# A change to a kernel

A Trainium2 kernel in raw Bass. Each change is traced through the code before it is run; then its result is given, and at the end why.

## The inputs

From the reference program:

~~~python
kernel_name = 'mk_adj_preln_d2_adj_r2_aa3cb6'
~~~

The reference program's inputs, by name, type and shape:

~~~text
x: float32 [128, 128, 128]
adj: float32 [128, 128]
L0_gnn_W1: float32 [128, 128]
L0_gnn_b1: float32 [128]
L0_gnn_W2: float32 [128, 128]
L0_gnn_b2: float32 [128]
L1_gnn_Wg0: float32 [128, 128]
L1_gnn_bg0: float32 [128]
L1_gnn_Wg1: float32 [128, 128]
L1_gnn_bg1: float32 [128]
L1_gnn_Wih: float32 [4, 512, 128]
L1_gnn_Whh: float32 [4, 512, 128]
L1_gnn_bih: float32 [4, 512]
L1_gnn_bhh: float32 [4, 512]
~~~

## The kernel

This version passes the check below. Parts that the changes do not touch are left out, as marked.

~~~python
from contextlib import ExitStack
import concourse.bass as bass
from concourse import mybir
F32 = mybir.dt.float32
ALU = mybir.AluOpType
ACT = mybir.ActivationFunctionType
AX_X = mybir.AxisListType.X
N = 128
F = 32
LEAF = 16
LEVELS = 4
SPLITS = [[64], [32, 96], [16, 48, 80, 112]]
LANES = 2 * LEVELS
QR_SWEEPS = 16
DEFLATE = 8.0 * 2.0 ** -24
QR_EPS2 = (2.0 ** -24) ** 2
TINY = 1e-30
QR_PER = 97
RAYLEIGH_CLIP = 1e-5
REGULAR = 1e-12
REFINES = 2
BATCH, D = 128, 128
GB = 4
STREAMS = 4
ROUNDS = BATCH // (GB * STREAMS)
GW = GB * D
SKIPS = 4
LN_EPS = 1e-5
GATE_I, GATE_F, GATE_G, GATE_O = range(4)
HALF = GW // 2
CELLS = [(1, 0, 0, GB // 2), (1, 0, GB // 2, GB // 2)] + [(p, j, 0, GB) for p in range(2, SKIPS + 1) for j in range(p)]
class Tally:
    def __init__(self, sem, base=0):
        self.sem, self.base, self.n = sem, base, 0
    def did(self, ins):
        ins.then_inc(self.sem, 1)
        self.n += 1
    def last(self, eng):
        eng.wait_ge(self.sem, self.base + self.n)
def build(nc, t_in, out):
    with ExitStack() as ctx:
        def sb(name, shape, dt=F32):
            return ctx.enter_context(nc.sbuf_tensor(name, shape, dt))
        def sem(name):
            return ctx.enter_context(nc.semaphore(name))
        banks = [ctx.enter_context(nc.psum_tensor(f"bank{i}", [128, 512], F32)) for i in range(8)]
        adj = sb("adj", [N, N])
        ident = sb("ident", [N, N + 1])
        ones = sb("ones", [N, N])
        below = sb("below", [N, N + 1])
        iota_f = sb("iota_f", [N, N])
        iota_p = sb("iota_p", [N, 1])
        grid = sb("grid", [N, F])
        Lap = sb("Lap", [N, N])
        A = sb("A", [N, N])
        uB = sb("uB", [N, N])
        u_c = sb("u_c", [N, 1])
        wB = sb("wB", [N, N])
        sc = sb("sc", [N, 64])
        scp = sb("scp", [N, 64])
        Um = sb("Um", [N, N])
        hB = sb("hB", [N, N])
        eB = sb("eB", [N, N])
        dB = sb("dB", [N, N])
        m = [sb(f"m{i}", [N, N]) for i in range(10)]
        PV = sb("PV", [N, N * F])
        RC = sb("RC", [N, N * LANES])
        NE = sb("NE", [N, N * LANES])
        BIG = sb("BIG", [N, N * F])
        leaf = sb("leaf", [N, 8 * LEAF + 64])
        leaf3 = sb("leaf3", [N, 10 * LEAF])
        leaf2 = sb("leaf2", [N, 7 * LEAF])
        U = sb("U", [N, N])
        UT = sb("UT", [N, N])
        QT = sb("QT", [N, N])
        cnt = sb("cnt", [N, F])
        XG = sb("XG", [N, F])
        r32 = sb("r32", [N, F])
        D4 = sb("D4", [N, LEVELS, N])
        EV = sb("EV", [N, LEVELS, N])
        E4 = sb("E4", [N, LEVELS, N])
        wrow = sb("wrow", [N, 6, N])
        V4 = sb("V4", [N, LEVELS, N])
        lam4 = sb("lam4", [N, LEVELS])
        X = sb("X", [N, BATCH, D])
        stats = sb("stats", [N, BATCH, 6])
        ln = sb("ln", [N, 4, BATCH])
        wT = sb("wT", [N, 2, SKIPS, 4 * D])
        adjT = sb("adjT", [N, N])
        bias_nat = sb("bias_nat", [4 * SKIPS, 2, D])
        bias = sb("bias", [N, 4 * SKIPS])
        W1, W2, Wg0, Wg1 = sb("W1", [N, D]), sb("W2", [N, D]), sb("Wg0", [N, D]), sb("Wg1", [N, D])
        b1 = sb("b1", [N, 1])
        b2B, bg0B, bg1B = sb("b2B", [N, D]), sb("bg0B", [N, D]), sb("bg1B", [N, D])
        G0 = sb("G0", [N, N])
        spare = sb("spare", [N, 16 * GW])
        w_nat = spare[:, 0:2 * SKIPS * 4 * D].rearrange("n (c p g h) -> n c p g h", c=2, p=SKIPS, g=4)
        x_in = sem("x_in")
        weights_in = sem("weights_in")
# ... lines 100 to 107 left out
        def per_stream(name):
            return [sem(f"{name}{i}") for i in range(STREAMS)]
        h_ready, agg_ready, agg_kept, hid_ready, relu_ready = map(per_stream, ("h", "agg", "aggk", "hid", "relu"))
        out_ready, out_kept, back_ready, x1_ready = map(per_stream, ("o", "ok", "back", "x1"))
# ... lines 112 to 116 left out
        PARTS = sum(2 for _, j, _, _ in CELLS if j)
        adj_in = sem("adj_in")
        consts = sem("consts")
        v_ = sem("v_")
        hv = sem("hv")
        x_ready = sem("x_ready")
        xb_ready = sem("xb_ready")
        s2_ready = sem("s2_ready")
# ... lines 125 to 127 left out
        p_ready = sem("p_ready")
        a_ready = sem("a_ready")
        leaf_ready = sem("leaf_ready")
        leaf_sign = sem("leaf_sign")
# ... lines 132 to 141 left out
        STEPS = N - 1
# ... lines 143 to 149 left out
        pi, rho, w16, we, y16, ey, c16, gam, ne16, neg16 = (leaf3[:, c * LEAF:(c + 1) * LEAF] for c in range(10))
        pieces = [BIG[:, c * GW:(c + 1) * GW] for c in range(8)] + [PV[:, c * GW:(c + 1) * GW] for c in range(8)] \
            + [spare[:, c * GW:(c + 1) * GW] for c in range(16)]
        gI, gF, gG, gO, cS, HS, tS, hS = ([pieces[STREAMS * c + i] for i in range(STREAMS)] for c in range(8))
        hs, mixS, linS, yS, zS = gI, gF, gG, gO, cS
        def batches(v):
            return v.rearrange("p (b t) -> p b t", b=GB)
        bank = [[banks[2 * i + c % 2][:] for c in range(4)] for i in range(STREAMS)]
        def gate(i, q, T):
            return banks[2 * i + (q in (GATE_F, GATE_O))][:, HALF * (q in (GATE_G, GATE_O)):][:, 0:T]
        x_dram = t_in["x"].rearrange("b n d -> n b d")
        out_dram = out.rearrange("b n d -> n b d")
        X_CHUNKS = 4
        @block.sync
        def _(sp):
            sp.dma_start(adj[:], t_in["adj"]).then_inc(adj_in, 16)
            for c in range(X_CHUNKS):
                r = slice(c * BATCH // X_CHUNKS, (c + 1) * BATCH // X_CHUNKS)
                sp.dma_start(X[:, r, :], x_dram[:, r, :]).then_inc(x_in, 16)
            for c, name in enumerate(("L1_gnn_Wih", "L1_gnn_Whh")):
# ... lines 170 to 185 left out
        def _(pool):
# ... lines 187 to 203 left out
            S = lambda i, n=1: sg[:, i:i + n]
            PAR, NEG1, HALF, T0, R_, P_, SIG, OG = 0, 2, 4, 10, 12, 14, 16, 18
            q = Tally(pool_q)
            def op(ins):
                q.did(ins)
                q.last(pool)
# ... lines 210 to 213 left out
            TT = nc.gpsimd.tensor_tensor
            TS = nc.gpsimd.tensor_scalar
            with nc.gpsimd.Fori(0, QR_SWEEPS) as k:
                pool.sem_clear(pool_q)
                q = Tally(pool_q)
                def op(ins):
                    q.did(ins)
                    q.last(pool)
# ... lines 222 to 278 left out
        def _(act):
            act.wait_ge(rs_in, 1)
            nc.scalar.activation(m[5][:], m[4][:], ACT.Sqrt).then_inc(rs_out, 1)
            for k in range(STEPS):
                act.wait_ge(s2_ready, k + 1)
                nc.scalar.activation(sc[:, 0:1], banks[5][:, 0:1], ACT.Sqrt).then_inc(sigma_ready, 1)
                act.wait_ge(u_ready, k + 1)
                nc.scalar.activation(Um[:, k:k + 1], u_c[:], ACT.Copy).then_inc(um_kept, 1)
            for c in range(2 * SKIPS):
                act.wait_ge(w_turned, c + 1)
                nc.scalar.activation(wT[:, c // SKIPS, c % SKIPS, :], banks[c % 2][:], ACT.Copy).then_inc(w_kept, 1)
            act.wait_ge(small_turned, 1)
            nc.scalar.activation(adjT[:], banks[0][:, 0:N], ACT.Copy).then_inc(w_kept, 1)
            nc.scalar.activation(bias[:], banks[0][:, N:N + 4 * SKIPS], ACT.Copy).then_inc(w_kept, 1)
            act.wait_ge(small_turned, 2)
            nc.scalar.activation(G0[:], banks[1][:, 0:N], ACT.Copy).then_inc(w_kept, 1)
            act.wait_ge(ln_var, 1)
            nc.scalar.activation(ln[:, 2, :], ln[:, 1, :], ACT.Sqrt).then_inc(ln_dev, 1)
            act.wait_ge(rs_in, 2)
            nc.scalar.activation(sc[:, 24:28], sc[:, 20:24], ACT.Sqrt).then_inc(rs_out, 1)
            def batch(it, i, b):
                return it * (STREAMS * GB) + (i * GB + b)
            def normalize(it, i, done):
                for b in range(GB):
                    at = bass.ds(batch(it, i, b), 1)
                    last = nc.scalar.activation(hs[i][:, b * D:(b + 1) * D],
                                                X[:, at, :].rearrange("p b d -> p (b d)"), ACT.Relu,
                                                bias=ln[:, 3, at], scale=ln[:, 2, at])
                last.then_inc(done, 1)
# ... lines 308 to 318 left out
            with nc.scalar.Fori(0, ROUNDS) as it:
# ... lines 320 to 327 left out
                for c, (p, j, _, nb) in enumerate(CELLS):
                    T = nb * (N // p)
# ... lines 330 to 341 left out
        B = [b[:, 0:N] for b in banks]
        M = [x[:] for x in m]
        @block.tensor
        def _(pe):
            n = [0]
            def mms(*jobs):
                n[0] += 1
                pe.wait_ge(to_pe, n[0])
                for j in jobs:
                    if len(j) == 2:
                        last = nc.tensor.transpose(j[0], j[1], ident[:, 0:N])
                    else:
                        last = nc.tensor.matmul(j[0], j[1], j[2], start=True, stop=True)
                last.then_inc(from_pe, 1)
            def householder(k):
                pe.wait_ge(x_ready, k + 1)
                nc.tensor.matmul(banks[5][:, 0:1], ident[:, N:N + 1].to_broadcast([N, N]), ident[:, N:N + 1],
                                 start=True, stop=True).then_inc(s2_ready, 1)
                nc.tensor.matmul(B[0], ident[:, N:N + 1].to_broadcast([N, N]), ident[:, 0:N],
                                 start=True, stop=True).then_inc(xb_ready, 1)
                pe.wait_ge(u_ready, k + 1)
                pe.wait_ge(a_ready, k + 1)
                nc.tensor.matmul(banks[2][:, 0:1], A[:], u_c[:], start=True, stop=True)
                nc.tensor.matmul(B[1], u_c[:].to_broadcast([N, N]), A[:],
                                 start=True, stop=True).then_inc(p_ready, 1)
# ... lines 367 to 394 left out
            K = 4 * SKIPS
# ... lines 396 to 398 left out
            pe.wait_ge(w_kept, 2 * SKIPS + 2)
            nc.tensor.matmul(banks[1][:, 0:N], bg0B[:], adjT[:], start=True, stop=True).then_inc(small_turned, 1)
            for f in range(F):
                pe.wait_ge(stv, f + 1)
                ins = nc.tensor.matmul(banks[6][:, 0:1], BIG[:, f * N:(f + 1) * N], ones[:, 0:1],
                                       start=(f == 0), stop=(f == F - 1))
            ins.then_inc(from_pe, 1)
            mms((B[3], V4[:, 0, :]), (banks[6][:, 0:1], sc[:, 30:31].to_broadcast([N, N]), ones[:, 0:1]))
            mms((B[3], M[1], QT[:]), (B[4], QT[:], M[1]), (banks[5][:, 0:1], QT[:], sc[:, 31:32]))
# ... lines 408 to 434 left out
            with nc.tensor.Fori(0, ROUNDS) as it:
# ... lines 436 to 457 left out
                for c, (p, j, b0, nb) in enumerate(CELLS):
                    W = N // p
                    for i in range(STREAMS):
                        if c == 0:
                            pe.wait_ge(H_ready[i], it + 1)
                        else:
                            pe.wait_ge(hidden_ready[i], it * len(CELLS) + c)
                        xt = batches(HS[i])[:, b0:b0 + nb, j:(W - 1) * p + j + 1:p]
                        for q in (GATE_I, GATE_G, GATE_F, GATE_O):
                            if q == GATE_F and j == 0:
                                continue
                            dst = gate(i, q, nb * W)
                            r = slice(q * D, (q + 1) * D)
                            last = nc.tensor.matmul(dst, wT[:, 0, p - 1, r], xt, start=True, stop=(j == 0))
                            if j:
# ... lines 473 to 475 left out
                for i in range(STREAMS):
                    pe.wait_ge(hidden_ready[i], it * len(CELLS) + len(CELLS))
                    for b in range(GB):
                        last = nc.tensor.transpose(bank[i][0][:, b * D:(b + 1) * D], HS[i][:, b * N:(b + 1) * N],
                                                   ident[:, 0:N])
                    last.then_inc(turned_ready[i], 1)
        @block.vector
        def _(dve):
            t = Tally(v_)
            V = nc.vector
            asked, answered = [0], [0]
            def op(ins):
                t.did(ins)
                t.last(dve)
            def ask(ins):
                ins.then_inc(to_pe, 1)
                asked[0] += 1
                answered[0] += 1
                dve.wait_ge(from_pe, answered[0])
            def S(i, n=1):
                return sc[:, i:i + n]
            def total(dst, a, b, alu=ALU.add, junk=None):
                op(V.tensor_tensor_reduce(out=(m[9][:] if junk is None else junk), in0=a, in1=b, scale=1.0, scalar=0.0,
                                          op0=ALU.mult, op1=alu, accum_out=dst))
            I = ident[:, 0:N]
            op(V.memset(sc[:], 0.0))
            op(V.memset(eB[:], 0.0))
            op(V.memset(hB[:], 0.0))
            op(V.memset(Um[:], 0.0))
            dve.wait_ge(adj_in, 16)
            dve.wait_ge(consts, 7)
            op(V.tensor_reduce(S(1), adj[:], AX_X, ALU.add))
            total(S(2), adj[:], I)
            op(V.tensor_tensor(S(3), S(1), S(2), ALU.subtract))
            ask(V.scalar_tensor_tensor(out=M[0], in0=I, scalar=S(3), in1=adj[:], op0=ALU.mult, op1=ALU.add))
            op(V.tensor_copy(M[1], B[3]))
            op(V.tensor_scalar(M[3], M[1], 0.0, None, ALU.is_gt))
            V.tensor_scalar(M[4], M[1], TINY, None, ALU.max).then_inc(rs_in, 1)
            dve.wait_ge(rs_in, 1)
            dve.wait_ge(rs_out, 1)
            op(V.reciprocal(M[5], M[5]))
            op(V.tensor_tensor(M[2], M[5], M[5], ALU.mult))
            op(V.tensor_tensor(M[2], M[2], M[4], ALU.mult))
            op(V.tensor_scalar(M[2], M[2], -0.5, 1.5, ALU.mult, ALU.add))
            op(V.tensor_tensor(M[2], M[2], M[5], ALU.mult))
            op(V.tensor_tensor(M[4], M[2], M[3], ALU.mult))
            total(S(7), M[4], I)
            op(V.tensor_tensor(M[5], M[1], I, ALU.mult))
            op(V.tensor_tensor(M[5], M[5], adj[:], ALU.subtract))
            ask(V.scalar_tensor_tensor(out=M[6], in0=M[5], scalar=S(7), in1=M[4], op0=ALU.mult, op1=ALU.mult))
            op(V.tensor_tensor(Lap[:], M[6], B[3], ALU.add))
            op(V.tensor_scalar(Lap[:], Lap[:], 0.5, None, ALU.mult))
            op(V.tensor_tensor(ident[:, N:N + 1], Lap[:, 0:1], below[:, 0:1], ALU.mult))
            V.tensor_copy(A[:], Lap[:]).then_inc(a_ready, 1)
            V.tensor_copy(sc[:, 40:41], sc[:, 1:2]).then_inc(x_ready, 1)
            HV = 14
            SS, DEN, G_, K2, NHU, NHW, WC, TX = 10, 11, 12, 13, 14, 15, 16, 17
            def householder(k, base):
                h = Tally(hv, base)
                def op(ins):
                    h.did(ins)
                    h.last(dve)
                nxt = slice(k + 1, k + 2)
                dve.wait_ge(xb_ready, k + 1)
                dve.wait_ge(a_ready, k + 1)
                op(V.tensor_copy(uB[:], B[0]))
                op(V.tensor_scalar(S(SS), uB[:, nxt], 0.0, 2.0, ALU.is_ge, ALU.mult))
                dve.wait_ge(sigma_ready, k + 1)
                op(V.tensor_scalar(S(SS), S(SS), 1.0, S(0), ALU.subtract, ALU.mult))
                if k:
                    dve.wait_ge(um_kept, k)
                V.scalar_tensor_tensor(out=u_c[:], in0=ident[:, nxt], scalar=S(SS), in1=ident[:, N:N + 1],
                                       op0=ALU.mult, op1=ALU.add).then_inc(u_ready, 1)
                op(V.scalar_tensor_tensor(out=S(DEN), in0=uB[:, nxt], scalar=S(SS), in1=banks[5][:, 0:1],
                                          op0=ALU.mult, op1=ALU.add))
                op(V.tensor_scalar(S(DEN), S(DEN), TINY, None, ALU.add))
                op(V.reciprocal(hB[:, k:k + 1], S(DEN)))
                op(V.tensor_copy(eB[:, k:k + 1], S(SS)))
                op(V.tensor_tensor(uB[:, nxt], uB[:, nxt], S(SS), ALU.add))
                dve.wait_ge(u_ready, k + 1)
                hk = hB[:, k:k + 1]
                op(V.tensor_scalar(S(NHU), u_c[:], hk, -1.0, ALU.mult, ALU.mult))
                dve.wait_ge(p_ready, k + 1)
                op(V.tensor_tensor_reduce(out=wB[:], in0=B[1], in1=uB[:], scale=1.0, scalar=0.0,
                                          op0=ALU.mult, op1=ALU.add, accum_out=S(G_)))
                op(V.tensor_scalar(S(K2), S(G_), hk, -0.5, ALU.mult, ALU.mult))
                op(V.scalar_tensor_tensor(out=S(WC), in0=u_c[:], scalar=S(K2), in1=banks[2][:, 0:1],
                                          op0=ALU.mult, op1=ALU.add))
                op(V.scalar_tensor_tensor(out=wB[:], in0=uB[:], scalar=S(K2), in1=B[1],
                                          op0=ALU.mult, op1=ALU.add))
                op(V.tensor_scalar(S(NHW), S(WC), hk, -1.0, ALU.mult, ALU.mult))
                op(V.scalar_tensor_tensor(out=S(TX), in0=wB[:, nxt], scalar=S(NHU), in1=A[:, nxt],
                                          op0=ALU.mult, op1=ALU.add))
                op(V.scalar_tensor_tensor(out=S(TX), in0=uB[:, nxt], scalar=S(NHW), in1=S(TX),
                                          op0=ALU.mult, op1=ALU.add))
                V.tensor_tensor(ident[:, N:N + 1], S(TX), below[:, nxt], ALU.mult).then_inc(x_ready, 1)
                op(V.scalar_tensor_tensor(out=A[:], in0=wB[:], scalar=S(NHU), in1=A[:], op0=ALU.mult, op1=ALU.add))
                V.scalar_tensor_tensor(out=A[:], in0=uB[:], scalar=S(NHW), in1=A[:],
                                       op0=ALU.mult, op1=ALU.add).then_inc(a_ready, 1)
                return h.n
            HPER = 17
            n1 = householder(0, 0)
            assert n1 == HPER, n1
            for k in range(1, LEAF):
                householder(k, k * HPER)
            dve.wait_ge(a_ready, LEAF + 1)
            dve.wait_ge(x_ready, LEAF + 1)
            ask(V.tensor_tensor(M[2], A[:], I, ALU.mult))
            op(V.tensor_copy(d16, banks[3][:, 0:LEAF]))
            op(V.tensor_tensor(e16, eB[:, 0:LEAF], eB[:, 0:LEAF], ALU.mult))
            op(V.memset(e16[:, LEAF - 1:LEAF], 0.0))
            op(V.scalar_tensor_tensor(out=S(8), in0=eB[:, LEAF - 1:LEAF], scalar=-1.0, in1=eB[:, LEAF - 1:LEAF],
                                      op0=ALU.mult, op1=ALU.max))
            V.tensor_tensor(d16[:, LEAF - 1:LEAF], d16[:, LEAF - 1:LEAF], S(8), ALU.subtract).then_inc(leaf_ready, 1)
            for k in range(LEAF, STEPS):
                householder(k, k * HPER)
            dve.wait_ge(a_ready, N)
            dve.wait_ge(um_kept, STEPS)
            dve.wait_ge(x_in, 16 * X_CHUNKS)
# ... lines 595 to 597 left out
            def deviations(n):
                st = stats[:].rearrange("p b s -> p s b")
                mean, var, inv, off = (ln[:, c, :] for c in range(4))
                op(V.tensor_tensor(mean, st[:, 1, :], st[:, 4, :], ALU.subtract))
                op(V.tensor_tensor(off, mean, mean, ALU.mult))
                op(V.tensor_tensor(var, st[:, 2, :], st[:, 5, :], ALU.add))
                op(V.scalar_tensor_tensor(out=var, in0=off, scalar=D / 4.0, in1=var, op0=ALU.mult, op1=ALU.add))
                op(V.tensor_tensor(mean, st[:, 1, :], st[:, 4, :], ALU.add))
                V.tensor_scalar(var, var, 1.0 / D, LN_EPS, ALU.mult, ALU.add).then_inc(ln_var, 1)
                dve.wait_ge(ln_var, n)
                dve.wait_ge(ln_dev, n)
                op(V.reciprocal(inv, inv))
                op(V.tensor_tensor(off, inv, inv, ALU.mult))
                op(V.tensor_tensor(off, off, var, ALU.mult))
                op(V.tensor_scalar(off, off, -0.5, 1.5, ALU.mult, ALU.add))
                op(V.tensor_tensor(inv, off, inv, ALU.mult))
                V.scalar_tensor_tensor(out=off, in0=mean, scalar=-0.5, in1=inv, op0=ALU.mult, op1=ALU.mult)\
                    .then_inc(ln_done, 1)
            ask(V.tensor_tensor(M[2], A[:], I, ALU.mult))
            op(V.tensor_copy(dB[:], B[3]))
            op(V.tensor_tensor(M[1], B[4], below[:, 0:N], ALU.mult))
            ask(V.tensor_tensor(M[1], M[1], hB[:], ALU.mult))
            op(V.tensor_copy(M[0], B[3]))
            op(V.tensor_copy(M[8], B[4]))
            ask(V.tensor_tensor(M[6], I, M[0], ALU.subtract))
            for r in range(6):
                op(V.tensor_copy(M[3], B[3]))
                ask(V.tensor_copy(M[4], B[4]))
                op(V.tensor_tensor(M[6], M[6], B[5], ALU.add))
            ask(V.tensor_tensor(M[7], M[6], hB[:], ALU.mult))
            ask(V.tensor_copy(M[5], B[3]))
            op(V.tensor_tensor(QT[:], I, B[3], ALU.subtract))
            deviations(1)
            LO, HI, H1, H2, LAM = 18, 19, 33, 34, 35
            op(V.scalar_tensor_tensor(out=M[0], in0=eB[:], scalar=-1.0, in1=eB[:], op0=ALU.mult, op1=ALU.max))
            op(V.tensor_copy(M[1], M[0]))
            op(V.tensor_tensor(M[1][:, 1:N], M[1][:, 1:N], M[0][:, 0:N - 1], ALU.add))
            op(V.tensor_tensor(M[3], dB[:], M[1], ALU.subtract))
            op(V.tensor_reduce(S(LO), M[3], AX_X, ALU.min))
            op(V.tensor_tensor(M[3], dB[:], M[1], ALU.add))
            op(V.tensor_reduce(S(HI), M[3], AX_X, ALU.max))
            op(V.tensor_scalar(S(H1), S(HI), S(LO), 1.001 / (N * F), ALU.subtract, ALU.mult))
            op(V.scalar_tensor_tensor(out=S(LO), in0=S(H1), scalar=-0.5, in1=S(LO), op0=ALU.mult, op1=ALU.add))
            op(V.tensor_tensor(M[2], eB[:], eB[:], ALU.mult))
            op(V.tensor_scalar(M[2], M[2], TINY, -1.0, ALU.max, ALU.mult))
            PV3 = PV[:].rearrange("p (i f) -> p i f", f=F)
            def sturm(sem):
                op(V.tensor_tensor(PV3, dB[:].unsqueeze(2).to_broadcast([N, N, F]),
                                   XG[:].unsqueeze(1).to_broadcast([N, N, F]), ALU.subtract))
                s = Tally(sem)
                half = F // 2
                for i in range(N - 1):
                    for a in (0, half):
                        if i:
                            dve.wait_ge(sem, s.n - 1)
                        s.did(V.reciprocal(r32[:, a:a + half], PV[:, i * F + a:i * F + a + half]))
                    for a in (0, half):
                        dve.wait_ge(sem, s.n - 1)
                        nx = PV[:, (i + 1) * F + a:(i + 1) * F + a + half]
                        s.did(V.scalar_tensor_tensor(out=nx, in0=r32[:, a:a + half], scalar=M[2][:, i:i + 1],
                                                     in1=nx, op0=ALU.mult, op1=ALU.add))
                s.last(dve)
                op(V.tensor_scalar(PV[:], PV[:], 0.0, None, ALU.is_lt))
                op(V.tensor_reduce(cnt[:], PV[:].rearrange("p (i f) -> p f i", f=F), AX_X, ALU.add))
            op(V.tensor_scalar(XG[:], grid[:], S(H1), S(LO), ALU.mult, ALU.add))
            sturm(st1)
            for f in range(F):
                V.tensor_scalar(BIG[:, f * N:(f + 1) * N], iota_f[:], cnt[:, f:f + 1], None, ALU.is_ge).then_inc(stv, 1)
            answered[0] += 1
            dve.wait_ge(from_pe, answered[0])
            op(V.tensor_scalar(S(LAM), banks[6][:, 0:1], 1.0, S(H1), ALU.subtract, ALU.mult))
            op(V.tensor_tensor(S(LAM), S(LAM), S(LO), ALU.add))
            op(V.tensor_scalar(S(H2), S(H1), 1.0 / F, None, ALU.mult))
            op(V.tensor_scalar(XG[:], iota_f[:, 0:F], S(H2), S(LAM), ALU.mult, ALU.add))
            sturm(st2)
            op(V.tensor_scalar(cnt[:], cnt[:], iota_p[:], None, ALU.is_le))
            op(V.tensor_reduce(S(9), cnt[:], AX_X, ALU.add))
            op(V.tensor_scalar(S(9), S(9), 0.5, S(H2), ALU.subtract, ALU.mult))
            op(V.tensor_tensor(S(LAM), S(LAM), S(9), ALU.add))
            for l in range(LEVELS):
                op(V.tensor_copy(D4[:, l, :], dB[:] if l == 0 else D4[:, l - 1, :]))
                op(V.tensor_copy(EV[:, l, :], eB[:] if l == 0 else EV[:, l - 1, :]))
                op(V.tensor_copy(lam4[:, l:l + 1], S(LAM)))
                for c in (SPLITS[l - 1] if l else []):
                    op(V.tensor_scalar(D4[:, l, c - 1:c + 1], D4[:, l, c - 1:c + 1], M[0][:, c - 1:c], None,
                                       ALU.subtract))
                    op(V.memset(EV[:, l, c - 1:c], 0.0))
            op(V.tensor_tensor(E4[:], EV[:], EV[:], ALU.mult))
            op(V.tensor_scalar(E4[:], E4[:], TINY, -1.0, ALU.max, ALU.mult))
            op(V.memset(wrow[:], 0.0))
            for l in range(3):
                for c in SPLITS[l]:
                    op(V.memset(wrow[:, l, c - 1:c], 1.0))
                    op(V.tensor_scalar(wrow[:, l, c:c + 1], eB[:, c - 1:c], 0.0, -2.0, ALU.is_ge, ALU.mult))
                    op(V.tensor_scalar(wrow[:, l, c:c + 1], wrow[:, l, c:c + 1], 1.0, None, ALU.add))
                    op(V.tensor_scalar(wrow[:, 3 + l, c - 1:c + 1], M[0][:, c - 1:c].to_broadcast([N, 2]), 2.0 ** 0.5,
                                       None, ALU.mult))
            NE3 = NE[:].rearrange("p (i l) -> p i l", l=LANES)
            DM3 = PV[:, 0:N * LANES].rearrange("p (i l) -> p i l", l=LANES)
            RC3 = RC[:].rearrange("p (i l) -> p i l", l=LANES)
            op(V.memset(NE[:], 0.0))
            for l in range(LEVELS):
                op(V.tensor_copy(NE3[:, 1:N, l], E4[:, l, 0:N - 1]))
                op(V.tensor_copy(NE3[:, 1:N, LEVELS + l], E4[:, l, 0:N - 1][:, ::-1]))
            def twisted(sem, vectors):
                for l in range(LEVELS):
                    op(V.tensor_scalar(DM3[:, :, l], D4[:, l, :], lam4[:, l:l + 1], None, ALU.subtract))
                    op(V.tensor_scalar(DM3[:, :, LEVELS + l], D4[:, l, :][:, ::-1], lam4[:, l:l + 1], None,
                                       ALU.subtract))
                s = Tally(sem)
                for i in range(N - 1):
                    cur, nx = slice(i * LANES, (i + 1) * LANES), slice((i + 1) * LANES, (i + 2) * LANES)
                    s.did(V.reciprocal(RC[:, cur], PV[:, cur]))
                    s.last(dve)
                    s.did(V.tensor_tensor(r32[:, 0:LANES], RC[:, cur], NE[:, nx], ALU.mult))
                    s.last(dve)
                    s.did(V.tensor_tensor(PV[:, nx], r32[:, 0:LANES], PV[:, nx], ALU.add))
                    s.last(dve)
                op(V.reciprocal(RC[:, (N - 1) * LANES:], PV[:, (N - 1) * LANES:N * LANES]))
                op(V.tensor_scalar(RC[:], RC[:], 1e15, -1e15, ALU.min, ALU.max))
                for l in range(LEVELS):
                    qf, qb = DM3[:, :, l], DM3[:, :, LEVELS + l][:, ::-1]
                    rf, rb = RC3[:, :, l], RC3[:, :, LEVELS + l][:, ::-1]
                    op(V.scalar_tensor_tensor(out=M[3], in0=qb, scalar=lam4[:, l:l + 1], in1=qf,
                                              op0=ALU.add, op1=ALU.add))
                    op(V.tensor_tensor(M[3], M[3], D4[:, l, :], ALU.subtract))
                    op(V.scalar_tensor_tensor(out=M[4], in0=M[3], scalar=-1.0, in1=M[3], op0=ALU.mult, op1=ALU.max))
                    op(V.tensor_reduce(S(9), M[4], AX_X, ALU.min))
                    op(V.tensor_scalar(M[4], M[4], S(9), None, ALU.is_le))
                    total(S(9), M[3], M[4])
                    op(V.memset(M[5][:, 0:1], 0.0))
                    op(V.tensor_tensor(M[5][:, 1:N], EV[:, l, 0:N - 1], rb[:, 1:N], ALU.mult))
                    op(V.tensor_tensor_scan(M[6], M[5], M[4], 0.0, ALU.mult, ALU.add))
                    op(V.tensor_tensor(M[5], EV[:, l, :], rf, ALU.mult))
                    op(V.tensor_tensor_scan(M[7][:, ::-1], M[5][:, ::-1], M[4][:, ::-1], 0.0, ALU.mult, ALU.add))
                    op(V.tensor_tensor(M[6], M[6], M[7], ALU.add))
                    op(V.tensor_tensor(V4[:, l, :], M[6], M[4], ALU.subtract))
                    total(S(20 + l), V4[:, l, :], V4[:, l, :])
                    if not vectors:
                        op(V.reciprocal(S(29), S(20 + l)))
                        op(V.tensor_tensor(S(9), S(9), S(29), ALU.mult))
                        op(V.tensor_scalar(S(9), S(9), RAYLEIGH_CLIP, -RAYLEIGH_CLIP, ALU.min, ALU.max))
                        op(V.tensor_tensor(lam4[:, l:l + 1], lam4[:, l:l + 1], S(9), ALU.add))
            twisted(tw1, False)
            twisted(tw2, True)
            V.tensor_copy(S(41), S(20)).then_inc(rs_in, 1)
            dve.wait_ge(rs_out, 2)
            op(V.reciprocal(S(24, 4), S(24, 4)))
            for l in range(LEVELS):
                op(V.tensor_scalar(V4[:, l, :], V4[:, l, :], S(24 + l), None, ALU.mult))
            op(V.tensor_tensor(S(30), lam4[:, 0:1], ident[:, N - 1:N], ALU.mult))
            op(V.scalar_tensor_tensor(out=S(31), in0=ident[:, 64:65], scalar=wrow[:, 0, 64:65], in1=ident[:, 63:64],
                                      op0=ALU.mult, op1=ALU.add))
            ask(V.tensor_copy(S(42), S(30)))
            op(V.tensor_scalar(S(43), banks[6][:, 0:1], DEFLATE, None, ALU.mult))
            CC, ZZ, LF = 44, 47, 50
            for l in range(3):
                total(S(CC + l), V4[:, 0, :], wrow[:, l, :])
                op(V.scalar_tensor_tensor(out=M[3], in0=V4[:, l + 1, :], scalar=-1.0, in1=V4[:, l + 1, :],
                                          op0=ALU.mult, op1=ALU.max))
                total(S(ZZ + l), M[3], wrow[:, 3 + l, :])
                op(V.tensor_scalar(S(ZZ + l), S(ZZ + l), S(43), None, ALU.is_le))
# ... lines 760 to 763 left out
            for l in (2, 1, 0):
                op(V.tensor_tensor(S(LF), S(LF), S(CC + l), ALU.subtract))
                op(V.scalar_tensor_tensor(out=S(LF), in0=S(LF), scalar=S(ZZ + l), in1=S(CC + l),
                                          op0=ALU.mult, op1=ALU.add))
            ask(V.tensor_copy(M[1], B[3]))
            op(V.tensor_copy(UT[:], B[3]))
            op(V.tensor_copy(S(32), banks[5][:, 0:1]))
            ask(V.tensor_copy(U[:], B[4]))
            for r in range(REFINES):
                if r:
                    ask(V.tensor_tensor(U[:], U[:], B[3], ALU.add))
                ask(V.tensor_copy(M[0], B[3]))
                op(V.tensor_copy(M[1], B[4]))
                op(V.tensor_copy(M[2], B[5]))
                total(S(51), M[1], I)
                total(S(52), M[2], I)
                op(V.reciprocal(S(52), S(52)))
                op(V.tensor_tensor(S(51), S(51), S(52), ALU.mult))
                ask(V.tensor_scalar(M[5], I, S(51), None, ALU.mult))
                op(V.tensor_scalar(M[3], B[6], S(51), None, ALU.subtract))
                op(V.tensor_tensor(M[4], I, M[2], ALU.subtract))
                op(V.tensor_tensor(M[6], M[4], B[6], ALU.mult))
                op(V.tensor_tensor(M[6], M[6], M[1], ALU.add))
# ... lines 787 to 790 left out
                op(V.tensor_scalar(M[3], M[3], REGULAR, None, ALU.add))
                op(V.reciprocal(M[3], M[3]))
                ask(V.tensor_tensor(M[5], M[6], M[3], ALU.mult))
                op(V.tensor_tensor(UT[:], UT[:], B[4], ALU.add))
            ask(V.tensor_tensor(U[:], U[:], B[3], ALU.add))
            op(V.tensor_copy(S(53), banks[3][:, 0:1]))
            op(V.tensor_scalar(S(54), S(53), 0.0, None, ALU.is_lt))
            op(V.tensor_tensor(S(55), S(53), S(53), ALU.mult))
            op(V.tensor_scalar(S(55), S(55), 1e-8, None, ALU.is_gt))
            op(V.tensor_tensor(S(54), S(54), S(LF), ALU.subtract))
            op(V.scalar_tensor_tensor(out=S(54), in0=S(54), scalar=S(55), in1=S(LF), op0=ALU.mult, op1=ALU.add))
            op(V.tensor_scalar(S(54), S(54), 2.0, -1.0, ALU.mult, ALU.add))
# ... lines 803 to 806 left out
            def group(it, i):
                return bass.ds(it * (STREAMS * GB) + i * GB, GB)
            with V.Fori(0, ROUNDS) as it:
# ... lines 810 to 820 left out
                for i in range(STREAMS):
                    dve.wait_ge(x1_ready[i], it + 1)
                    for b in range(GB):
                        at = bass.ds(it * (STREAMS * GB) + (i * GB + b), 1)
                        V.bn_stats(stats[:, at, :].rearrange("p b s -> p (b s)"),
                                   X[:, at, :].rearrange("p b d -> p (b d)")).then_inc(bn_done, 1)
            dve.wait_ge(bn_done, 2 * BATCH)
            deviations(2)
            for i in range(STREAMS):
                V.tensor_copy(sc[:, 56 + i:57 + i], sc[:, 62:63]).then_inc(sum_ready[i], 1)
            with V.Fori(0, ROUNDS) as it:
# ... lines 832 to 842 left out
                for c, (p, j, b0, nb) in enumerate(CELLS):
                    W = N // p
                    T = nb * W
# ... lines 846 to 870 left out
_INS = ['x', 'adj', 'L0_gnn_W1', 'L0_gnn_b1', 'L0_gnn_W2', 'L0_gnn_b2', 'L1_gnn_Wg0', 'L1_gnn_bg0', 'L1_gnn_Wg1',
        'L1_gnn_bg1', 'L1_gnn_Wih', 'L1_gnn_Whh', 'L1_gnn_bih', 'L1_gnn_bhh']
_OUTS = [((BATCH, N, D), 'float32')]
def kernel(**inputs):
# ... lines 875 to 880 left out
    for name in _INS:
        a = _np.ascontiguousarray(inputs[name])
        arrays[f"in_{name}"] = a
        args[name] = nc.dram_tensor(f"in_{name}", a.shape, _mybir.dt.from_np(a.dtype), kind="ExternalInput").ap()
    o = nc.dram_tensor("out_0", _OUTS[0][0], F32, kind="ExternalOutput").ap()
# ... lines 886 to 889 left out
~~~

## The check

Each version is built for the chip and then run in the instruction-level simulator with its race detector on. The run must end, and the outputs must be finite and agree with the reference within bounds. A version can fail by a data race, a semaphore race, a deadlock, NaN or inf, wrong values, a read of memory that it has not written, or a refusal by the build. The simulator fills memory that was never written with NaN and refuses most reads of bytes that still belong to an earlier tile.

## Change 1, to the kernel above

~~~diff
--- before.py
+++ after.py
@@ -53,7 +53,7 @@
         grid = sb("grid", [N, F])
         Lap = sb("Lap", [N, N])
         A = sb("A", [N, N])
-        uB = sb("uB", [N, N])
+        uB = sb("uB", [N, 2, N])
         u_c = sb("u_c", [N, 1])
         wB = sb("wB", [N, N])
         sc = sb("sc", [N, 64])
@@ -65,7 +65,6 @@
         m = [sb(f"m{i}", [N, N]) for i in range(10)]
         PV = sb("PV", [N, N * F])
         RC = sb("RC", [N, N * LANES])
-        NE = sb("NE", [N, N * LANES])
         BIG = sb("BIG", [N, N * F])
         leaf = sb("leaf", [N, 8 * LEAF + 64])
         leaf3 = sb("leaf3", [N, 10 * LEAF])
@@ -78,7 +77,6 @@
         r32 = sb("r32", [N, F])
         D4 = sb("D4", [N, LEVELS, N])
         EV = sb("EV", [N, LEVELS, N])
-        E4 = sb("E4", [N, LEVELS, N])
         wrow = sb("wrow", [N, 6, N])
         V4 = sb("V4", [N, LEVELS, N])
         lam4 = sb("lam4", [N, LEVELS])
@@ -528,52 +526,68 @@
             op(V.tensor_tensor(ident[:, N:N + 1], Lap[:, 0:1], below[:, 0:1], ALU.mult))
             V.tensor_copy(A[:], Lap[:]).then_inc(a_ready, 1)
             V.tensor_copy(sc[:, 40:41], sc[:, 1:2]).then_inc(x_ready, 1)
-            HV = 14
-            SS, DEN, G_, K2, NHU, NHW, WC, TX = 10, 11, 12, 13, 14, 15, 16, 17
+            SGN, DEN, G_, K2, NHU, NHW, WC, W1C, TX, NHUM, NHWM, ACOL = range(10, 22)
             def householder(k, base):
                 h = Tally(hv, base)
-                def op(ins):
+                def step(ins):
                     h.did(ins)
-                    h.last(dve)
+                    return h.base + h.n
                 nxt = slice(k + 1, k + 2)
+                uk = uB[:, k % 2]
+                e_k, nh = eB[:, k:k + 1], hB[:, k:k + 1]
                 dve.wait_ge(xb_ready, k + 1)
-                dve.wait_ge(a_ready, k + 1)
-                op(V.tensor_copy(uB[:], B[0]))
-                op(V.tensor_scalar(S(SS), uB[:, nxt], 0.0, 2.0, ALU.is_ge, ALU.mult))
+                n_sgn = step(V.tensor_scalar(S(SGN), B[0][:, nxt], 0.0, 2.0, ALU.is_ge, ALU.mult))
+                n_row = step(V.tensor_copy(uk, B[0]))
+                dve.wait_ge(hv, n_sgn)
                 dve.wait_ge(sigma_ready, k + 1)
-                op(V.tensor_scalar(S(SS), S(SS), 1.0, S(0), ALU.subtract, ALU.mult))
+                n_e = step(V.tensor_scalar(e_k, S(SGN), 1.0, S(0), ALU.subtract, ALU.mult))
+                dve.wait_ge(hv, n_e)
                 if k:
                     dve.wait_ge(um_kept, k)
-                V.scalar_tensor_tensor(out=u_c[:], in0=ident[:, nxt], scalar=S(SS), in1=ident[:, N:N + 1],
+                V.scalar_tensor_tensor(out=u_c[:], in0=ident[:, nxt], scalar=e_k, in1=ident[:, N:N + 1],
                                        op0=ALU.mult, op1=ALU.add).then_inc(u_ready, 1)
-                op(V.scalar_tensor_tensor(out=S(DEN), in0=uB[:, nxt], scalar=S(SS), in1=banks[5][:, 0:1],
-                                          op0=ALU.mult, op1=ALU.add))
-                op(V.tensor_scalar(S(DEN), S(DEN), TINY, None, ALU.add))
-                op(V.reciprocal(hB[:, k:k + 1], S(DEN)))
-                op(V.tensor_copy(eB[:, k:k + 1], S(SS)))
-                op(V.tensor_tensor(uB[:, nxt], uB[:, nxt], S(SS), ALU.add))
+                n_den = step(V.scalar_tensor_tensor(out=S(DEN), in0=uk[:, nxt], scalar=e_k, in1=banks[5][:, 0:1],
+                                                    op0=ALU.mult, op1=ALU.add))
+                dve.wait_ge(hv, n_den)
+                n_u = step(V.tensor_tensor(uk[:, nxt], uk[:, nxt], e_k, ALU.add))
+                n_neg = step(V.tensor_scalar(S(DEN), S(DEN), TINY, -1.0, ALU.add, ALU.mult))
+                dve.wait_ge(hv, n_neg)
+                n_h = step(V.reciprocal(nh, S(DEN)))
+                dve.wait_ge(a_ready, k + 1)
+                step(V.tensor_tensor(S(ACOL), A[:, nxt], below[:, nxt], ALU.mult))
+                dve.wait_ge(hv, n_h)
                 dve.wait_ge(u_ready, k + 1)
-                hk = hB[:, k:k + 1]
-                op(V.tensor_scalar(S(NHU), u_c[:], hk, -1.0, ALU.mult, ALU.mult))
+                step(V.tensor_tensor(S(NHU), u_c[:], nh, ALU.mult))
+                n_off = step(V.tensor_scalar(S(NHUM), u_c[:], nh, below[:, nxt], ALU.mult, ALU.mult))
                 dve.wait_ge(p_ready, k + 1)
-                op(V.tensor_tensor_reduce(out=wB[:], in0=B[1], in1=uB[:], scale=1.0, scalar=0.0,
-                                          op0=ALU.mult, op1=ALU.add, accum_out=S(G_)))
-                op(V.tensor_scalar(S(K2), S(G_), hk, -0.5, ALU.mult, ALU.mult))
-                op(V.scalar_tensor_tensor(out=S(WC), in0=u_c[:], scalar=S(K2), in1=banks[2][:, 0:1],
-                                          op0=ALU.mult, op1=ALU.add))
-                op(V.scalar_tensor_tensor(out=wB[:], in0=uB[:], scalar=S(K2), in1=B[1],
-                                          op0=ALU.mult, op1=ALU.add))
-                op(V.tensor_scalar(S(NHW), S(WC), hk, -1.0, ALU.mult, ALU.mult))
-                op(V.scalar_tensor_tensor(out=S(TX), in0=wB[:, nxt], scalar=S(NHU), in1=A[:, nxt],
-                                          op0=ALU.mult, op1=ALU.add))
-                op(V.scalar_tensor_tensor(out=S(TX), in0=uB[:, nxt], scalar=S(NHW), in1=S(TX),
-                                          op0=ALU.mult, op1=ALU.add))
-                V.tensor_tensor(ident[:, N:N + 1], S(TX), below[:, nxt], ALU.mult).then_inc(x_ready, 1)
-                op(V.scalar_tensor_tensor(out=A[:], in0=wB[:], scalar=S(NHU), in1=A[:], op0=ALU.mult, op1=ALU.add))
-                V.scalar_tensor_tensor(out=A[:], in0=uB[:], scalar=S(NHW), in1=A[:],
+                n_g = step(V.tensor_tensor_reduce(out=wB[:], in0=B[1], in1=uk, scale=1.0, scalar=0.0,
+                                                  op0=ALU.mult, op1=ALU.add, accum_out=S(G_)))
+                dve.wait_ge(hv, n_g)
+                n_k = step(V.tensor_scalar(S(K2), S(G_), nh, 0.5, ALU.mult, ALU.mult))
+                dve.wait_ge(hv, n_k)
+                n_wc = step(V.scalar_tensor_tensor(out=S(WC), in0=u_c[:], scalar=S(K2), in1=banks[2][:, 0:1],
+                                                   op0=ALU.mult, op1=ALU.add))
+                n_w1 = step(V.scalar_tensor_tensor(out=S(W1C), in0=uk[:, nxt], scalar=S(K2), in1=B[1][:, nxt],
+                                                   op0=ALU.mult, op1=ALU.add))
+                dve.wait_ge(hv, n_wc)
+                step(V.tensor_scalar(S(NHWM), S(WC), nh, below[:, nxt], ALU.mult, ALU.mult))
+                dve.wait_ge(hv, n_w1)
+                n_tx = step(V.scalar_tensor_tensor(out=S(TX), in0=S(W1C), scalar=S(NHUM), in1=S(ACOL),
+                                                   op0=ALU.mult, op1=ALU.add))
+                dve.wait_ge(hv, n_tx)
+                V.scalar_tensor_tensor(out=ident[:, N:N + 1], in0=uk[:, nxt], scalar=S(NHWM), in1=S(TX),
+                                       op0=ALU.mult, op1=ALU.add).then_inc(x_ready, 1)
+                n_wb = step(V.scalar_tensor_tensor(out=wB[:], in0=uk, scalar=S(K2), in1=B[1],
+                                                   op0=ALU.mult, op1=ALU.add))
+                step(V.tensor_tensor(S(NHW), S(WC), nh, ALU.mult))
+                dve.wait_ge(hv, n_wb)
+                n_a = step(V.scalar_tensor_tensor(out=A[:], in0=wB[:], scalar=S(NHU), in1=A[:],
+                                                  op0=ALU.mult, op1=ALU.add))
+                dve.wait_ge(hv, n_a)
+                V.scalar_tensor_tensor(out=A[:], in0=uk, scalar=S(NHW), in1=A[:],
                                        op0=ALU.mult, op1=ALU.add).then_inc(a_ready, 1)
                 return h.n
-            HPER = 17
+            HPER = 19
             n1 = householder(0, 0)
             assert n1 == HPER, n1
             for k in range(1, LEAF):
@@ -619,14 +633,14 @@
             ask(V.tensor_tensor(M[1], M[1], hB[:], ALU.mult))
             op(V.tensor_copy(M[0], B[3]))
             op(V.tensor_copy(M[8], B[4]))
-            ask(V.tensor_tensor(M[6], I, M[0], ALU.subtract))
+            ask(V.tensor_tensor(M[6], I, M[0], ALU.add))
             for r in range(6):
                 op(V.tensor_copy(M[3], B[3]))
                 ask(V.tensor_copy(M[4], B[4]))
                 op(V.tensor_tensor(M[6], M[6], B[5], ALU.add))
             ask(V.tensor_tensor(M[7], M[6], hB[:], ALU.mult))
             ask(V.tensor_copy(M[5], B[3]))
-            op(V.tensor_tensor(QT[:], I, B[3], ALU.subtract))
+            op(V.tensor_tensor(QT[:], I, B[3], ALU.add))
             deviations(1)
             LO, HI, H1, H2, LAM = 18, 19, 33, 34, 35
             op(V.scalar_tensor_tensor(out=M[0], in0=eB[:], scalar=-1.0, in1=eB[:], op0=ALU.mult, op1=ALU.max))
@@ -682,8 +696,6 @@
                     op(V.tensor_scalar(D4[:, l, c - 1:c + 1], D4[:, l, c - 1:c + 1], M[0][:, c - 1:c], None,
                                        ALU.subtract))
                     op(V.memset(EV[:, l, c - 1:c], 0.0))
-            op(V.tensor_tensor(E4[:], EV[:], EV[:], ALU.mult))
-            op(V.tensor_scalar(E4[:], E4[:], TINY, -1.0, ALU.max, ALU.mult))
             op(V.memset(wrow[:], 0.0))
             for l in range(3):
                 for c in SPLITS[l]:
@@ -692,26 +704,24 @@
                     op(V.tensor_scalar(wrow[:, l, c:c + 1], wrow[:, l, c:c + 1], 1.0, None, ALU.add))
                     op(V.tensor_scalar(wrow[:, 3 + l, c - 1:c + 1], M[0][:, c - 1:c].to_broadcast([N, 2]), 2.0 ** 0.5,
                                        None, ALU.mult))
-            NE3 = NE[:].rearrange("p (i l) -> p i l", l=LANES)
             DM3 = PV[:, 0:N * LANES].rearrange("p (i l) -> p i l", l=LANES)
             RC3 = RC[:].rearrange("p (i l) -> p i l", l=LANES)
-            op(V.memset(NE[:], 0.0))
-            for l in range(LEVELS):
-                op(V.tensor_copy(NE3[:, 1:N, l], E4[:, l, 0:N - 1]))
-                op(V.tensor_copy(NE3[:, 1:N, LEVELS + l], E4[:, l, 0:N - 1][:, ::-1]))
             def twisted(sem, vectors):
                 for l in range(LEVELS):
                     op(V.tensor_scalar(DM3[:, :, l], D4[:, l, :], lam4[:, l:l + 1], None, ALU.subtract))
                     op(V.tensor_scalar(DM3[:, :, LEVELS + l], D4[:, l, :][:, ::-1], lam4[:, l:l + 1], None,
                                        ALU.subtract))
                 s = Tally(sem)
-                for i in range(N - 1):
-                    cur, nx = slice(i * LANES, (i + 1) * LANES), slice((i + 1) * LANES, (i + 2) * LANES)
-                    s.did(V.reciprocal(RC[:, cur], PV[:, cur]))
-                    s.last(dve)
-                    s.did(V.tensor_tensor(r32[:, 0:LANES], RC[:, cur], NE[:, nx], ALU.mult))
-                    s.last(dve)
-                    s.did(V.tensor_tensor(PV[:, nx], r32[:, 0:LANES], PV[:, nx], ALU.add))
+                split_at = {c: l for l, cuts in enumerate(SPLITS) for c in cuts}
+                for i in range(1, N):
+                    last, at = (i - 1) * LANES, i * LANES
+                    s.did(V.reciprocal(RC[:, last:last + LANES], PV[:, last:last + LANES]))
+                    for lane, row in ((0, i - 1), (LEVELS, N - 1 - i)):
+                        live = split_at.get(row + 1, LEVELS - 1) + 1
+                        nx = PV[:, at + lane:at + lane + live]
+                        dve.wait_ge(sem, s.n if lane == 0 else s.n - 1)
+                        s.did(V.scalar_tensor_tensor(out=nx, in0=RC[:, last + lane:last + lane + live],
+                                                     scalar=M[2][:, row:row + 1], in1=nx, op0=ALU.mult, op1=ALU.add))
                     s.last(dve)
                 op(V.reciprocal(RC[:, (N - 1) * LANES:], PV[:, (N - 1) * LANES:N * LANES]))
                 op(V.tensor_scalar(RC[:], RC[:], 1e15, -1e15, ALU.min, ALU.max))
~~~

### Trace

1. Hunks in order.
 - `uB` goes from [N, N] to [N, 2, N]: +512 bytes per partition.
 - `NE` is removed: −4096 bytes.
 - `E4` is removed: −2048 bytes.
 - `householder` is rewritten. It touches `sc` columns 10–21, `uB[:, k % 2]`, `eB`, `hB`, `wB`, `A`, `u_c`, `ident[:, N]`, banks 0, 1, 2 and 5, and `hv`. `HPER` goes from 17 to 19.
 - `M[6]` and `QT` use add instead of subtract.
 - The `E4` arithmetic and the `NE3` fill go.
 - The `twisted` recurrence reads `M[2]` and skips split lanes, on `tw1`/`tw2`.
 - SBUF use falls, so space closes.

2. Count of `step` in one call: sgn 1, row 2, e 3, den 4, u 5, neg 6, h 7, ACOL 8, NHU 9, off 10, g 11, k 12, wc 13, w1 14, NHWM 15, tx 16, wb 17, NHW 18, a 19. `assert n1 == HPER` holds with 19. `range(10, 22)` yields 12 values for 12 names, SGN=10 to ACOL=21. Bases are 0, 19, …, and the last is 126·19 = 2394, ending at 2413. The last wait, `n_a`, is on count 19, so `hv` is exactly the base when the next call starts. `hv` is incremented only in DVE program order, and VectorE is strict FIFO by the Trainium skill, so a wait for count n with one newer instruction outstanding means instruction n. `sturm` has the same form, `dve.wait_ge(sem, s.n - 1)`.

3. Are same-engine reads ordered by a wait? The Trainium skill says a Vector read after write without a semaphore can be stale, so each is listed.
 - `n_e` reads SGN after `hv >= n_sgn`, and S(0) after `sigma_ready`.
 - `u_c` and `n_den` read `e_k` after `n_e`. That covers `n_row`, so `uk` is complete too.
 - `n_u` and `n_neg` follow `n_den`. They write different bytes.
 - `n_h` follows `n_neg`.
 - NHU and NHUM follow `n_h` and `u_ready`.
 - `n_g` reads `uk` after the `n_h` wait (7 ≥ 5) and bank 1 after `p_ready`.
 - K2 follows `n_g`; `n_wc` and `n_w1` follow `n_k`.
 - NHWM follows `n_wc`.
 - `n_tx` needs W1C (wait `n_w1`), NHUM (10 ≤ 14) and ACOL (8 ≤ 14).
 - The `ident` write needs TX and NHWM: the wait on 16 covers 15.
 - `n_wb` overwrites `wB` after `n_g`.
 - `n_a` needs `wB` (17) and NHU (9).
 - The last A update needs NHW (18) and A (19): the wait on 19.
 No read is left open.

4. The `a_ready` wait moved from the top to before ACOL. What did it protect? First, `uB`: the final update of call k−1 may still be reading its row while call k runs `n_row`. With k=1 the row being read is slot 0 and the row being written is slot 1. At k=2 slot 0 is rewritten. Its last reader is the final update of call 0, and call 1 passed `dve.wait_ge(a_ready, 2)`: one initial increment plus call 0. At k=126, slot 0 was last read in call 124, and call 125 waited for 126, which includes it. Second, NHW: the pending update reads S(NHW), and call k rewrites it at step 18, after `a_ready`. NHU's reader `n_a` was waited for. A itself is first read by ACOL, after the moved wait. Closed.

5. Can PE overwrite something DVE still reads once `x_ready` rises earlier? PE then writes bank 5 and bank 0. Bank 5's reader `n_den` and bank 0's readers `n_sgn` and `n_row` completed long before. `n_wb` reads bank 1 after `x_ready`, but PE writes banks 2 and 1 only after `pe.wait_ge(a_ready, k + 1)`, whose increment is on the final A update. DVE reads bank 1 while PE writes 5 and 0: different banks, so no collision. ACT reads bank 5 before `sigma_ready`; DVE reads it after. ACT's next S(0) write follows `x_ready`, behind the `n_e` wait.

6. `u_c` rewrite in call k: PE's reads ended at the previous `p_ready`, ACT's at `um_kept >= k`, DVE's with `n_wc`. `ident[:, N]` rewrite: PE's reads ended at `xb_ready`, and the DVE read in the `u_c` instruction at `u_ready`. Both are ordered.

7. Operand rules. `n_sgn` reads one PSUM input. `n_w1`, `n_wb` and `n_g` each have one SBUF and one PSUM tensor. The pairs `nh` and `below[:, nxt]` are both fp32 pointer scalars. `uB[:, k % 2]` is an [N, N] row with dim 0 still the partitions.

8. Do the values agree? Old h = 1/(den+TINY); now `nh` = −h and is stored in `hB`. NHU = u·nh equals the old value. K2 = G·nh·0.5 equals G·h·(−0.5). The new x is below·A[:, nxt] + W1C·NHUM + uk[nxt]·NHWM, the old sum with the mask distributed; W1C equals `wB[:, nxt]`. A 0/1 mask changes no rounding. `eB` receives the same e. A zero column gives nh near −1e30 times zero, finite as before.

9. The `hB` sign downstream. `M[1] * hB` is now −P, so `I + M[0]` is the old I − P if `B[3]` is linear in `M[1]`. Six further rounds use even powers. `M[7] = M[6] * hB` flips sign, and `QT = I + B[3]` restores it. The PE jobs of this stretch are in lines 367 to 394, left out; a linear first product fits the two changed signs exactly.

10. `twisted`: is `M[2]` still −max(e², TINY)? It is written before `sturm`, then only read until both `twisted` calls are done. Neither `sturm`, the split loop nor `twisted` (M[3]–M[7], junk m[9]) writes it, so both calls see it.
 i=1: forward row 0, backward row 126. The old `NE3[:, 1]` held E4[0] and E4[126].
 i=64: rows 63 and 63; row+1=64 gives `live` = 1. Levels 1–3 have EV zeroed at 63, so only level 0 is coupled.
 i=32: forward row 31, key 32, `live` = 2; backward row 95, key 96, `live` = 2. These are right, since SPLITS[1] cuts levels 2 and 3.
 i=16: row 15 gives 3; backward row 111, key 112, gives 3.
 i=127: rows 126 and 0.
 Skipped lanes used to receive −TINY/pivot, negligible; they keep the D4−lam already written by the `DM3` ops.

11. Its waits: after the reciprocal (s.n=1) lane 0 waits for 1. The second lane waits for s.n−1=1, so the reciprocal is done; lanes 0–3 and 4–7 are disjoint. Then `s.last` waits for 3. The end is 127·3 = 381, the previous count. RC columns are written in full each trip, and the last column by the separate reciprocal.

12. Remaining uses of removed names: none in the printed code. `QT` and `UT` stages read no `uB`; use in omitted lines cannot be checked.

13. Weighing: no fault was found. The riskiest new access is `n_row` overlapping the previous call's A update; the alternate slot `uB[:, k % 2]` and the moved `dve.wait_ge(a_ready, k + 1)` close it. The remaining doubt is the hidden PE job list under the sign change. The forecast is that the version will pass.

Verdict before the run: it passes the check (chance of passing: 91 in 100).

### Result

The version passed the check.

## Why change 1 passed

A near version failed with a data race:

~~~text
RaceCondition: Single-core race (core 0)
WRITE(uB) without proper synchronization with prior op READ(uB) which is DVE instruction #51, but this WRITE is only synchronized with DVE instructions through #50.
Prior Instruction I-3586 : DVE TensorScalarPtr wait:S[hv]>=19 out=[dt.float32@A_set:[[128, 128], [1, 128]]] in=[dt.float32@uB_set:[[128, 128], [1, 128]], dt.float32@sc_set+15:[[64, 128], [1, 1]], dt.float32@A_set:[[128, 128], [1, 128]]] op0=AluOpType.mult reverse0=False op1=AluOpType.add reverse1=False apply_transpose=False is_tensor_scalar_addr=False is_scalar_tensor_tensor=True is_tensor_tensor_scan=False negate_second_output=False  update:S[a_ready]++1
[cut]
~~~

From that version to this one (the hunks that bear on the fault; 4 others are left out):

~~~diff
--- before.py
+++ after.py
@@ -54,5 +54,5 @@
         Lap = sb("Lap", [N, N])
         A = sb("A", [N, N])
-        uB = sb("uB", [N, N])
+        uB = sb("uB", [N, 2, N])
         u_c = sb("u_c", [N, 1])
         wB = sb("wB", [N, N])
@@ -534,8 +534,9 @@
                     return h.base + h.n
                 nxt = slice(k + 1, k + 2)
+                uk = uB[:, k % 2]
                 e_k, nh = eB[:, k:k + 1], hB[:, k:k + 1]
                 dve.wait_ge(xb_ready, k + 1)
                 n_sgn = step(V.tensor_scalar(S(SGN), B[0][:, nxt], 0.0, 2.0, ALU.is_ge, ALU.mult))
-                n_row = step(V.tensor_copy(uB[:], B[0]))
+                n_row = step(V.tensor_copy(uk, B[0]))
                 dve.wait_ge(hv, n_sgn)
                 dve.wait_ge(sigma_ready, k + 1)
@@ -584,5 +585,5 @@
                                                   op0=ALU.mult, op1=ALU.add))
                 dve.wait_ge(hv, n_a)
-                V.scalar_tensor_tensor(out=A[:], in0=uB[:], scalar=S(NHW), in1=A[:],
+                V.scalar_tensor_tensor(out=A[:], in0=uk, scalar=S(NHW), in1=A[:],
                                        op0=ALU.mult, op1=ALU.add).then_inc(a_ready, 1)
                 return h.n
~~~

The weakest place is the row copy at the start of a `householder` call. `x_ready` rises before the last two A updates, as it already did before the change, so `xb_ready` can let call k copy its row while call k−1's final update may still be reading its own row. The earlier kernel had one `uB`, but `dve.wait_ge(a_ready, k + 1)` stood ahead of the copy. Here that wait stands below it, just before ACOL.

`uk = uB[:, k % 2]` keeps the early copy safe. Call 1 writes slot 1 while call 0's update reads slot 0. Call 2 rewrites slot 0 only after call 1 passed `a_ready >= 2`, which counts the initial increment and call 0's final update.

The near version, with a single `uB`, shows what the slot prevents. The prior instruction I-3586 reads `uB`, `sc` column 15 (NHW) and A, waits on `hv >= 19` and increments `a_ready`: call 0's final update, DVE #51. The write is ordered only through #50. The message is cut before it names the writer; likely it is call 1's `n_row` copy.

The deciding rule comes from the message: between two VectorE instructions, a write needs synchronization with the earlier read even though both are on the same engine. Whether that overlap would do harm on the chip was not run.

The trace in hindsight. Step 4 decided it: it named the pending row read and closed it with the slot parity and the moved `a_ready` wait. The recounts hold: 19 `step` calls, a last `hv` count of 2413, and 381 in `twisted`. Step 9 rested on left-out PE jobs, and step 8's 0/1 mask on the left-out filling of `below`. The pass settles that the sign change and the mask give accepted values in the simulator, and that removing `NE`, `E4` and the old names breaks nothing in the hidden lines.

To carry over. When a wait is moved below a buffer's rewrite, list the reads it used to cover on the same engine. With two alternating slots, check by count that the wait passed in the previous call covers the slot's last reader.
